# A change to a kernel

A Trainium2 kernel in Tile for eight cores. Each change is traced through the code before it is run; then its result is given, and at the end why.

## The inputs

From the reference program:

~~~python
kernel_name = 'mk_prb_d1_jaxref_r8_a74348'
~~~

The reference program's inputs, by name, type and shape, before any split over the cores:

~~~text
L0_attn_x: bfloat16 [8, 512, 128]
L0_attn_Wqkv: bfloat16 [384, 128]
L0_attn_bqkv: bfloat16 [384]
L0_attn_Wo: bfloat16 [128, 128]
L0_attn_bo: bfloat16 [128]
L0_ffn_Wqkv: bfloat16 [6, 128, 3072]
L0_ffn_q_scale: bfloat16 [6, 64]
L0_ffn_k_scale: bfloat16 [6, 64]
L0_ffn_Wo: bfloat16 [6, 1024, 128]
L0_ffn_ln_g: bfloat16 [6, 128]
L0_ffn_ln_b: bfloat16 [6, 128]
L0_ffn_W1: bfloat16 [6, 128, 682]
L0_ffn_b1: bfloat16 [6, 682]
L0_ffn_W2: bfloat16 [6, 341, 128]
L0_ffn_b2: bfloat16 [6, 128]
~~~

## The kernel

This version passes the check below. Parts that the changes do not touch are left out, as marked.

~~~python
import math
import numpy as np
import concourse.bass as bass
import concourse.tile as tile
from concourse import mybir
BF = mybir.dt.bfloat16
F32 = mybir.dt.float32
A = mybir.AluOpType
AF = mybir.ActivationFunctionType
NPBF = mybir.dt.np(BF)
# ... lines 11 to 16 stand in the diff
def _tables():
    half = np.arange(0, DH, 2, dtype=np.float64)
# ... lines 19 to 22 left out
    sc = base[None, :] ** ((t[:, None] - S // 2) / 16.0)
    cos, sin = np.cos(fr).T, np.sin(fr).T
    sc = sc.T
# ... lines 26 to 28 left out
def _masks():
# ... lines 30 to 34 left out
    full = np.broadcast_to(np.stack([m0, m1], 1)[:, None], (128, 4, 2, 64))
# ... lines 36 to 44 stand in the diff
    def __init__(self, caps):
        self.eng = {}
        self.slots = {k: [0.0] * n for k, n in caps.items()}
# ... lines 48 to 59 stand in the diff
            if len(fr) < n:
# ... lines 61 to 68 left out
        self.eng[op.eng] = t + op.cost
        op.end = t + op.cost + op.lat
# ... lines 71 to 73 left out
def kernel(tc, ins, outs):
# ... lines 75 to 87 left out
    for hg in range(4):
# ... lines 89 to 92 left out
    for hg in range(4):
# ... lines 94 to 97 left out
    with st:
        cst = st.enter_context(tc.tile_pool(name="cst", bufs=1))
        wp = st.enter_context(tc.tile_pool(name="wp", bufs=2))
        kp = st.enter_context(tc.tile_pool(name="kp", bufs=2))
        sb = st.enter_context(tc.tile_pool(name="sb", bufs=2))
# ... lines 103 to 109 stand in the diff
        def after(later, earlier):
            tc.add_manual_dep(later.ins, earlier.ins.name,
                              mybir.DependencyInfo(mybir.DependencyClass.NoSync, mybir.DependencyReason.DATA), reason="order")
        drp = st.enter_context(tc.tile_pool(name="drp", bufs=2, space=bass.MemoryType.DRAM))
# ... lines 114 to 120 left out
        ident = cst.tile([128, 128], BF, name="ident")
        nc.scalar.dma_start(ident[:], identD[:, :])
        wqkv, wo, w1, w2 = [], [], [], []
        Wq, Wod, W1d, W2d = ins["L0_ffn_Wqkv"], ins["L0_ffn_Wo"], ins["L0_ffn_W1"], ins["L0_ffn_W2"]
        def load_qkv(l, q):
            t = wp.tile([128, 3072], BF, name="wqkv_", tag="wqkv")
            for half in range(2):
                q.dma_start(t[:, 1024 * half:1024 * half + 1024].rearrange("p (h j) -> p h j", j=32),
                            Wq[l][:, 0:2048].rearrange("p (h x j) -> p x h j", x=2, j=32)[:, half])
# ... lines 130 to 136 stand in the diff
            q.dma_start(t[:], Wod[l].rearrange("(p r) d -> r p d", r=128))
            wo.append(t)
# ... lines 139 to 146 left out
        for i, src in ((0, qs), (2, ks)):
# ... lines 148 to 157 left out
        e4t = cst.tile([128, 32], BF, name="e4t")
        nc.sync.dma_start(e4t[:], e4D[:, :])
        bct = cst.tile([128, 4, 128], BF, name="bct")
        nc.sync.dma_start(bct[:], bcD[:, :, :])
        oht = cst.tile([128, 4, 32], BF, name="oht")
# ... lines 163 to 165 left out
        masks = cst.tile([128, 2, 512], BF, name="masks")
# ... lines 167 to 176 left out
        acc = cst.tile([128, HT], F32, name="acc")
        nc.vector.memset(acc[:], 0.0)
        acc_lo = cst.tile([128, HT], F32, name="acc_lo")
# ... lines 180 to 198 left out
        X = [cst.tile([128, S], F32, name=f"X{i}") for i in range(2)]
        xs = [cst.tile([128, S], BF, name=f"xs{i}") for i in range(2)]
        xnT = cst.tile([128, S], BF, name="xnT")
# ... lines 202 to 208 stand in the diff
        stt = sm.tile([128, 4, 6], F32, name="stt")
# ... lines 210 to 213 left out
        rs = cst.tile([128, 4], F32, name="rs")
# ... lines 215 to 221 stand in the diff
                nc.tensor.transpose(pt[:, 0:128], xn[:, c, :], identF[:])
                nc.vector.tensor_copy(X[0][:, 128 * c:128 * c + 128], pt[:, 0:128])
# ... lines 224 to 238 left out
        rt, w1g, b1p = [], [], []
        def prep_layer(l):
# ... lines 241 to 257 left out
            b1p.append(t)
        K = [kp.tile([128, 2, 4, 32 + S], BF, name="K", tag="K") for i in range(2)]
# ... lines 260 to 506 stand in the diff
                yield plo
                pl = gen.tile([128, 2, HT], F32, name="pl", tag="gen")
# ... lines 509 to 522 stand in the diff
                yield gt
                nc.scalar.preload_act_table_set("gelu_and_others")
# ... lines 525 to 535 stand in the diff
                    for m, (o_, n) in enumerate(MB):
                        nc.tensor.matmul(dst[m][0:n], lhsT=w1g[l][:, base + o_:base + o_ + n], rhs=xh[:], start=True, stop=True)
                gls, hd = [], []
# ... lines 539 to 545 stand in the diff
                pre = Op("ACT", 1.28)
# ... lines 547 to 557 left out
                o = Op("DVE", 0.8, [p2o], free=[p2o])
                yield o
# ... lines 560 to 566 stand in the diff
            for k in range(3):
                p = Op("PE", 0.11, alloc=("gen", 1))
                yield p
                pt = gen.tile([128, 128], BF, name="ptb", tag="gen")
# ... lines 571 to 577 stand in the diff
                nc.vector.tensor_copy(wqp[:, i, :, 0:8], wT[:, :, 8 * i:8 * i + 8])
            xv = xnT[:].rearrange("p (a g t) -> p g a t", g=4, t=32)
            qk = [cst.tile([128, 4, 16, 32], BF, name=f"qkm{i}") for i in range(2)]
            for i in range(2):
                for r8 in range(4):
                    p = Op("PE", 0.5, alloc=("gen", 1))
                    yield p
                    ps = gen.tile([128, 4, 128], F32, name="pmq", tag="gen")
# ... lines 586 to 607 left out
            for r4 in range(4):
# ... lines 609 to 611 left out
                for r in range(4):
                    for g in range(4):
                        nc.tensor.matmul(pt[32 * g:32 * g + 32, r, :], lhsT=wom[:, 4 * r4 + r, :], rhs=ident[:],
                                         start=True, stop=True, tile_position=(0, 32 * g), skip_group_check=True)
                yield Op("DVE", 0.6, [p], free=[p])
                nc.vector.tensor_copy(woT[:, 4 * r4:4 * r4 + 4, :], pt[:])
            bof = cst.tile([128, 1], F32, name="bof")
            nc.vector.tensor_copy(bof[:], bo[:])
            vals = cst.tile([128, 4, 16, 32], BF, name="vals")
            vflat = vals[:].rearrange("p a r t -> p a (r t)")
            ms.update(qk=qk, vm=vm, ones32=ones32, woT=woT, bof=bof, vals=vals, vflat=vflat)
            yield from main_loop(False)
        def safe_head(nd, a, g, qh):
            qk, vm, ones32 = ms["qk"], ms["vm"], ms["ones32"]
            for rb in range(2):
                s_ = gen.tile([128, 512], F32, name="pms2", tag="gen")
                r0 = 8 * qh + 4 * rb
                nc.tensor.matmul(s_[:], lhsT=qk[0][32 * g:32 * g + 32, a, r0:r0 + 4, :].rearrange("p r t -> p (r t)"),
                                 rhs=qk[1][32 * g:32 * g + 32, a].rearrange("p r t -> p (r t)"), start=True, stop=True, tile_position=(32 * g, 0))
                mx = sm.tile([128, 1], F32, name="mx", tag="mx")
# ... lines 632 to 643 stand in the diff
                                     start=(rb == 0 and b == 0), stop=False, tile_position=(0, 32 * g), skip_group_check=True)
                    nc.tensor.matmul(nd[32 * g:32 * g + 32, 1, 128 * rb:128 * rb + 128], lhsT=ones32[:], rhs=pe[:, b, :],
                                     start=False, stop=(rb == 1 and b == 3), tile_position=(0, 32 * g), skip_group_check=True)
        ms = {}
        def main_loop(safe):
            qk, vm, ones32, woT, bof, vals, vflat = (ms[k] for k in ("qk", "vm", "ones32", "woT", "bof", "vals", "vflat"))
            for a in range(4):
                for qh in range(2):
                    nd = pnd.tile([128, 2, 256], F32, name="nd", tag="nd")
                    lastn = None
                    pend = []
                    def numden():
# ... lines 656 to 658 left out
                        for j in range(2):
                            b = 2 * b2 + j
                            nc.tensor.matmul(nd[32 * g:32 * g + 32, 0, :], lhsT=vm[:, h, b, :], rhs=pe[:, j, :], start=(b == 0), stop=False,
                                             tile_position=(0, 32 * g), skip_group_check=True)
                            nc.tensor.matmul(nd[32 * g:32 * g + 32, 1, :], lhsT=ones32[:], rhs=pe[:, j, :], start=False, stop=(b == 3),
                                             tile_position=(0, 32 * g), skip_group_check=True)
                        return n
                    for g in range(4):
# ... lines 667 to 672 left out
                        for b2 in range(2):
# ... lines 674 to 676 left out
                            for j in range(2):
                                b = 2 * b2 + j
                                nc.tensor.matmul(s_[:, j, :], lhsT=qk[1][32 * g:32 * g + 32, a, 4 * b:4 * b + 4, :].rearrange("p r t -> p (r t)"),
# ... lines 680 to 686 stand in the diff
                                lastn = yield from numden()
                    while pend:
# ... lines 689 to 704 left out
            for g in range(4):
# ... lines 706 to 708 left out
                for r in range(16):
                    nc.tensor.matmul(pg[:], lhsT=woT[32 * g:32 * g + 32, r, :], rhs=vals[32 * g:32 * g + 32, :, r, :],
                                     start=(r == 0), stop=(r == 15), tile_position=(32 * g, 0))
                yield Op("DVE", 0.2, [p])
# ... lines 713 to 719 stand in the diff
                t = wp.tile([128, 8, S], BF, name="rt_", tag="rt")
                for k in range(2):
                    for half in range(2):
                        yield Op("DVE", 0.54)
                        nc.vector.tensor_scalar(t[:, 4 * k + half, :], tabs[:, 2 * k, :], vec[:, 2 * k + half, l:l + 1], None, A.mult)
                        nc.vector.tensor_scalar(t[:, 4 * k + 2 + half, :], tabs[:, 2 * k + 1, :], vec[:, 2 * k + half, l:l + 1],
                                                -1.0 if half else 1.0, A.mult, A.mult)
                rt.append(t)
                yield Op("DVE", 0.31, [d])
                t = wp.tile([128, 682], BF, name="w1g_", tag="w1g")
                nc.vector.tensor_scalar(t[:], w1[l][:], vec[:, 4, l:l + 1], None, A.mult)
                w1g.append(t)
                p = Op("PE", 0.5, [d], alloc=("gen", 1))
                yield p
                pb = gen.tile([128, 6], F32, name="pb", tag="gen")
                for m, (o, n) in enumerate(MB):
                    nc.tensor.matmul(pb[0:n, m:m + 1], lhsT=w1[l][:, o:o + n], rhs=lnb[:, l:l + 1], start=True, stop=True)
                    nc.tensor.matmul(pb[0:n, 3 + m:4 + m], lhsT=w1[l][:, NI + o:NI + o + n], rhs=lnb[:, l:l + 1], start=True, stop=True)
                yield Op("DVE", 0.3, [p], free=[p])
                t = wp.tile([128, 6], F32, name="b1p_", tag="b1p")
# ... lines 740 to 768 stand in the diff
                    pend[k] = next(streams[k])
                else:
                    pend[k] = next(streams[k])
            lock = None
# ... lines 773 to 782 stand in the diff
                    t = mg.start(pend[k])
# ... lines 784 to 802 stand in the diff
                    del streams[k], pend[k]
# ... lines 804 to 815 left out
        with tc.If(redo > 0, preferred_fallthrough_block=False):
# ... lines 817 to 819 left out
            for _ in main_loop(True):
                pass
# ... lines 822 to 829 stand in the diff
            lo = HT * hf
            nc.vector.tensor_tensor(attnT[:, lo:lo + HT], attnT[:, lo:lo + HT], X[0][:, lo:lo + HT], A.add)
# ... lines 832 to 835 left out
        every = [kp.tile([128, 8, 256], BF, name=f"every{i}", tag="K") for i in range(2)]
        with tc.collective(replica_groups=[list(range(8))], shared_outs=[every[0][:], every[1][:]], sems=2) as cc:
            for hf in range(2):
                cc.remote_dma_broadcast_einops(every[hf][:], mine[:, 2 * hf:2 * hf + 2, :].rearrange("p c d -> p (c d)"), remote_sem=cc.sems[hf], repeat="R p f -> S p R f")
            for hf in range(2):
                cc.wait_inc(cc.sems[hf], 16, acquire=[every[hf][:]])
        ov = out.rearrange("b (c p) d -> p b c d", p=128)
        for hf in range(2):
            for c in range(2):
                nc.sync.dma_start(ov[:, :, 2 * hf + c, :], every[hf][:].rearrange("p b (c d) -> p b c d", c=2)[:, :, c, :])
~~~

## The check

Each version is built for the chip and then run in the instruction-level simulator with its race detector on. The run must end, and the outputs must be finite and agree with the reference within bounds. A version can fail by a data race, a semaphore race, a deadlock, NaN or inf, wrong values, a read of memory that it has not written, or a refusal by the build. The simulator fills memory that was never written with NaN and refuses most reads of bytes that still belong to an earlier tile. Tile gives a tile its slot at its first write; tiles of one tag take their slots in the order in which the code first writes them, while other ready work may be reordered; a deadlock over slots is found when the kernel is built.

## Change 1, to the kernel above

~~~diff
--- before.py
+++ after.py
@@ -11,6 +11,8 @@
 DEPTH, NH, DH, S, D, NI = 6, 16, 64, 512, 128, 341
 MB = [(0, 128), (128, 128), (256, 85)]
 HT = 256
+MFRAC, BSTART = 1.5, 30
+BIAS = {"M": 0.3, "P": 0.6}
 LOG_LIM = 43.0
 def input_shard_spec():
     return {"L0_attn_x": (("core_a", "core_b", "hbm"), None, None)}
@@ -36,9 +38,9 @@
     first = np.broadcast_to(np.stack([mf, m1], 1)[:, None], (128, 4, 2, 64))
     return np.stack([full, first], 0).reshape(2, 128, 512).astype(NPBF)
 class Op:
-    def __init__(self, eng, cost, deps=(), alloc=None, free=(), lat=0.0, tbl=0):
+    def __init__(self, eng, cost, deps=(), alloc=None, free=(), lat=0.0, tbl=0, need=()):
         cost *= 0.65 if eng == "PE" else 1.0
-        self.eng, self.cost, self.deps, self.alloc, self.free, self.lat, self.tbl = eng, cost, deps, alloc, free, lat, tbl
+        self.eng, self.cost, self.deps, self.alloc, self.free, self.lat, self.tbl, self.need = eng, cost, deps, alloc, free, lat, tbl, need
         self.end = 0.0
 class Merger:
     SYNC = 0.15
@@ -48,12 +50,11 @@
     def ready(self, op):
         t = self.eng.get(op.eng, 0.0)
         for d in op.deps:
-            t = max(t, d.end + self.SYNC)
+            for e in d if isinstance(d, list) else (d,):
+                t = max(t, e.end + self.SYNC)
         return t
     def start(self, op):
-        t = self.eng.get(op.eng, 0.0)
-        for d in op.deps:
-            t = max(t, d.end + self.SYNC)
+        t = self.ready(op)
         if op.alloc:
             pool, n = op.alloc
             fr = sorted(self.slots[pool])
@@ -103,7 +104,7 @@
         sm = st.enter_context(tc.tile_pool(name="sm", bufs=1))
         gen = st.enter_context(tc.tile_pool(name="gen", bufs=6, space=PS))
         psm = st.enter_context(tc.tile_pool(name="psm", bufs=1, space=PS))
-        small = psm.tile([128, 2, HT], F32, name="small")
+        small = psm.tile([128, 4, 128], F32, name="small")
         pnd = st.enter_context(tc.tile_pool(name="pnd", bufs=1, space=PS))
         def act(*a, **k):
             return nc.scalar.activation(*a, **k)
@@ -130,7 +131,7 @@
             q.dma_start(t[:, 2048:3072], Wq[l][:, 2048:3072])
             wqkv.append(t)
         def load_rest(l, q):
-            t = wp.tile([128, 682], BF, name="w1_", tag="w1")
+            t = wp.tile([128, 682], BF, name="w1_", tag="w1", bufs=1)
             q.dma_start(t[:], W1d[l])
             w1.append(t)
             t = wp.tile([128, 8, 128], BF, name="wo_", tag="wo")
@@ -202,7 +203,7 @@
         for t in xs:
             nc.vector.memset(t[64:128, 0:1], 0.0)
         def load_xf():
-            t = sb.tile([128, 4, 128], F32, name="xf", tag="xf", bufs=2)
+            t = sb.tile([128, 4, 128], F32, name="xf", tag="raw00", bufs=2)
             nc.vector.tensor_copy(t[:], x_tok[:])
             return t
         xf = load_xf()
@@ -215,7 +216,7 @@
         nc.scalar.activation(rs[:], mv[:, :, 1], AF.Ln, bias=eps[:])
         nc.scalar.activation(rs[:], rs[:], AF.Exp, scale=-0.5)
         def init_x(xf):
-            xn = sb.tile([128, 4, 128], F32, name="xn", tag="xf", bufs=2)
+            xn = sb.tile([128, 4, 128], F32, name="xn", tag="raw00", bufs=2)
             for c in range(4):
                 nc.vector.tensor_scalar(xn[:, c, :], xf[:, c, :], mv[:, c, 0:1], rs[:, c:c + 1], A.subtract, A.mult)
                 pt = gen.tile([128, 512], F32, name="pt", tag="gen")
@@ -260,247 +261,244 @@
         for t in K:
             nc.gpsimd.memset(t[:, :, :, 0:32], 0.0)
         vnat_prev = {}
-        def safe_exp(dst, ss, hf):
+        def safe_exp(dst, ss, tg):
             for hg in range(4):
-                sT = sm.tile([128, 128], F32, name="sT", tag=f"lv{hf}")
+                sT = sm.tile([128, 128], F32, name="sT", tag="n2s" + tg)
                 nc.vector.tensor_copy(sT[:], ss[:, hg].rearrange("p j t -> p (j t)"))
                 pt = gen.tile([128, 128], F32, name="sTp", tag="gen")
                 nc.tensor.transpose(pt[:], sT[:], identF[:])
                 mx = sm.tile([128, 1], F32, name="mx", tag="mx")
                 nc.vector.tensor_reduce(mx[:], pt[:], mybir.AxisListType.X, A.max)
-                sh = sm.tile([128, 128], F32, name="sh", tag=f"dl{hf}")
+                sh = sm.tile([128, 128], F32, name="sh", tag="dl" + tg)
                 nc.vector.tensor_scalar(sh[:], pt[:], mx[:], None, A.subtract)
-                eb = sm.tile([128, 128], BF, name="eb", tag=f"xh{hf}")
+                eb = sm.tile([128, 128], BF, name="eb", tag="rc" + tg)
                 act(eb[:], sh[:], AF.Exp, scale=8.0)
                 p2 = gen.tile([128, 128], BF, name="eTp", tag="gen")
                 nc.tensor.transpose(p2[:], eb[:], ident[:])
                 nc.vector.tensor_copy(dst[:, hg].rearrange("p j t -> p (j t)"), p2[:])
-        def half_stream(hf, layers, safe=False):
+        events = set()
+        atts = {}
+        xdep = {0: [], 1: []}
+        vtok = {}
+        adep = [[], [], [], []]
+        def chunk_stream(hf, cc, layers, safe=False):
+            c = 2 * hf + cc
+            t0 = 128 * c
             lo = HT * hf
-            T = lambda n: f"{n}{hf}"
-            dx0 = []
+            T = lambda n: f"{n}{hf}{cc}"
+            H = lambda n: f"{n}h{hf}"
+            small_ = small[:, c, :]
             for l in layers:
-                xsl = xs[0]
                 Kt = K[l % 2]
-                Ks = Kt[:, :, :, 32 + lo:32 + lo + HT]
-                small_ = small[:, hf, :]
+                Ks = Kt[:, :, :, 32 + t0:160 + t0]
+                start = [("prep", l)] + ([("ffn", hf, l - 1)] if l else [])
+                kgate = [("sc", 3, l - 2)] if l > 1 else []
                 def table(k):
-                    return rt[l][:, k:k + 2, lo:lo + HT].unsqueeze(2).to_broadcast([128, 2, 4, HT])
-                raw, rb, m2t = {}, {}, {}
-                evs = {0: [], 1: []}
-                def project(kind, j):
-                    if j == 0:
-                        raw[kind] = sb.tile([128, 2, 4, HT], BF, name="raw", tag=T("raw"), bufs=2)
+                    return rt[l][:, k:k + 2, t0:t0 + 128].unsqueeze(2).to_broadcast([128, 2, 4, 128])
+                raw, rb, m2t, evs, nn, rbd, fin = {}, {}, {}, {}, {}, {}, {}
+                def project(kind):
+                    evs[kind] = []
+                    ps_ = []
                     for half in range(2):
-                        p = Op("PE", 0.43, dx0, alloc=("gen", 1))
+                        p = Op("PE", 0.43, xdep[hf], alloc=("gen", 1), need=start)
                         yield p
-                        ps = gen.tile([128, 2, HT], F32, name="psqk", tag="gen")
-                        for i in range(2):
-                            col = 1024 * half + 512 * kind + 128 * (2 * j + i)
-                            nc.tensor.matmul(ps[:, i, :], lhsT=wqkv[l][:, col:col + 128], rhs=xsl[:, lo:lo + HT], start=True, stop=True)
+                        if half == 0:
+                            raw[kind] = sb.tile([128, 2, 4, 128], BF, name="raw", tag=T("raw"), bufs=2)
+                        ps = gen.tile([128, 4, 128], F32, name="psqk", tag="gen")
+                        for hg in range(4):
+                            col = 1024 * half + 512 * kind + 128 * hg
+                            nc.tensor.matmul(ps[:, hg, :], lhsT=wqkv[l][:, col:col + 128], rhs=xs[0][:, t0:t0 + 128], start=True, stop=True)
+                        ps_.append((p, ps))
+                    for half, (p, ps) in enumerate(ps_):
                         e = Op("ACT", 0.48, [p], free=[p])
                         yield e
-                        act(raw[kind][:, half, 2 * j:2 * j + 2, :], ps[:], AF.Copy)
+                        act(raw[kind][:, half], ps[:], AF.Copy)
                         evs[kind].append(e)
-                def square(kind, j, out):
-                    q = Op("DVE", 0.6, evs[kind][2 * j:2 * j + 2])
+                def square(kind):
+                    q = Op("DVE", 0.6, evs[kind])
                     yield q
-                    sq = sb.tile([128, 2, 2, HT], BF, name="sq", tag=T("sq"), bufs=2)
-                    nc.vector.tensor_tensor(sq[:], raw[kind][:, :, 2 * j:2 * j + 2, :], raw[kind][:, :, 2 * j:2 * j + 2, :], A.mult)
+                    sq = sb.tile([128, 2, 4, 128], BF, name="sq", tag=T("s"), bufs=2)
+                    nc.vector.tensor_tensor(sq[:], raw[kind][:], raw[kind][:], A.mult)
                     n = Op("PE", 0.43, [q])
                     yield n
                     for half in range(2):
-                        for i in range(2):
-                            hg = 2 * j + i
-                            nc.tensor.matmul(small_[32 * hg:32 * hg + 32], lhsT=e4t[:], rhs=sq[:, half, i, :],
+                        for hg in range(4):
+                            nc.tensor.matmul(small_[32 * hg:32 * hg + 32], lhsT=e4t[:], rhs=sq[:, half, hg, :],
                                              start=(half == 0), stop=(half == 1), tile_position=(0, 32 * hg), skip_group_check=True)
-                    out.append(n)
-                def norm(kind, deps, out):
-                    o1 = Op("DVE", 0.33, deps)
+                    nn[kind] = n
+                def norm(kind):
+                    o1 = Op("DVE", 0.2, [nn[kind]])
                     yield o1
-                    n2s = sm.tile([128, HT], F32, name="n2s", tag=T("n2s"))
+                    n2s = sm.tile([128, 128], F32, name="n2s", tag=T("n2s"))
                     nc.vector.tensor_scalar(n2s[:], small_, 1e-24, None, A.max)
-                    o2 = Op("ACT", 0.31 + 0.05 + 0.31, [o1], tbl=1)
+                    o2 = Op("ACT", 0.42, [o1], tbl=1)
                     yield o2
                     act(n2s[:], n2s[:], AF.Ln)
-                    rc = sm.tile([128, HT], BF, name="rc", tag=T("rc"))
+                    rc = sm.tile([128, 128], BF, name="rc", tag=T("rc"))
                     act(rc[:], n2s[:], AF.Exp, scale=-0.5)
-                    out += [o2, rc]
-                def spread(kind, o2, rc, out):
-                    rb[kind] = sb.tile([128, 4, HT], BF, name="rb", tag=T("rb"), bufs=2)
-                    ps_ = []
-                    for j in range(2):
-                        p = Op("PE", 0.43, [o2], alloc=("gen", 1))
-                        yield p
-                        pb_ = gen.tile([128, 2, HT], F32, name="pb_", tag="gen")
-                        for i in range(2):
-                            nc.tensor.matmul(pb_[:, i, :], lhsT=bct[:, 2 * j + i, :], rhs=rc[:], start=True, stop=True)
-                        ps_.append((p, pb_))
-                    for j, (p, pb_) in enumerate(ps_):
-                        e = Op("ACT", 0.48, [p], free=[p])
-                        yield e
-                        act(rb[kind][:, 2 * j:2 * j + 2, :], pb_[:], AF.Copy)
-                        out.append(e)
-                qa = None
+                    nn[kind] = (o2, rc)
+                def spread(kind):
+                    o2, rc = nn[kind]
+                    p = Op("PE", 0.43, [o2], alloc=("gen", 1))
+                    yield p
+                    pb_ = gen.tile([128, 4, 128], F32, name="pb_", tag="gen")
+                    for hg in range(4):
+                        nc.tensor.matmul(pb_[:, hg, :], lhsT=bct[:, hg, :], rhs=rc[:], start=True, stop=True)
+                    e = Op("ACT", 0.48, [p], free=[p])
+                    yield e
+                    rb[kind] = sb.tile([128, 4, 128], BF, name="rb", tag=T("rb"), bufs=2)
+                    act(rb[kind][:], pb_[:], AF.Copy)
+                    rbd[kind] = e
                 def rot_mul(kind, o):
-                    r = Op("DVE", 1.13, evs[kind])
-                    yield r
+                    yield Op("DVE", 0.6, evs[kind], need=kgate)
                     nc.vector.tensor_tensor(o, raw[kind][:], table(4 * kind), A.mult)
-                    r = Op("DVE", 1.13)
-                    yield r
-                    m2t[kind] = sb.tile([128, 2, 4, HT], BF, name="m2", tag=T("m2"), bufs=1)
+                    yield Op("DVE", 0.6)
+                    m2t[kind] = sb.tile([128, 2, 4, 128], BF, name="m2", tag=T("s"), bufs=2)
                     nc.vector.tensor_tensor(m2t[kind][:], raw[kind][:], table(4 * kind + 2), A.mult)
                 def rot_add(kind, o):
-                    r = Op("DVE", 1.2)
-                    yield r
+                    yield Op("DVE", 0.66)
                     for half in range(2):
                         nc.vector.tensor_tensor(o[:, half], o[:, half], m2t[kind][:, 1 - half], A.add)
-                def rot_norm(kind, o, deps, out):
-                    r = Op("DVE", 1.13, deps)
+                def rot_norm(kind, o):
+                    r = Op("DVE", 0.6, [rbd[kind]])
                     yield r
-                    nc.vector.tensor_tensor(o, o, rb[kind][:].unsqueeze(1).to_broadcast([128, 2, 4, HT]), A.mult)
-                    out.append(r)
-                n2k, nk, n2q, nq, rbk, rbq, Kd, Qd = [], [], [], [], [], [], [], []
-                yield from project(1, 0)
-                yield from project(1, 1)
-                yield from square(1, 0, n2k)
-                yield from square(1, 1, n2k)
-                yield from norm(1, n2k, nk)
-                yield from project(0, 0)
+                    nc.vector.tensor_tensor(o, o, rb[kind][:].unsqueeze(1).to_broadcast([128, 2, 4, 128]), A.mult)
+                    fin[kind] = r
+                yield from project(1)
+                yield from square(1)
+                yield from project(0)
+                yield from norm(1)
                 yield from rot_mul(1, Ks)
-                yield from spread(1, nk[0], nk[1], rbk)
-                yield from project(0, 1)
-                yield from square(0, 0, n2q)
-                yield from square(0, 1, n2q)
-                yield from norm(0, n2q, nq)
+                yield from spread(1)
+                yield from square(0)
+                yield from norm(0)
                 yield from rot_add(1, Ks)
-                yield from rot_norm(1, Ks, rbk, Kd)
-                yield from spread(0, nq[0], nq[1], rbq)
-                qa = sb.tile([128, 2, 4, HT], BF, name="qa", tag=T("qa"), bufs=1)
+                yield from rot_norm(1, Ks)
+                events.add(("k", c, l))
+                qa = sb.tile([128, 2, 4, 128], BF, name="qa", tag=T("qa"), bufs=1)
                 yield from rot_mul(0, qa[:])
-                vns, vss, vd = [], [], []
-                for cc in range(HT // 128):
-                    c = lo // 128 + cc
-                    vn = sb.tile([128, 1024], BF, name="vn", tag=T("vn"), bufs=3)
-                    es = []
-                    for j in range(2):
-                        p = Op("PE", 0.43, dx0, alloc=("gen", 1))
-                        yield p
-                        pv = gen.tile([128, 512], F32, name="psv", tag="gen")
-                        nc.tensor.matmul(pv[:], lhsT=xsl[:, 128 * c:128 * c + 128],
-                                         rhs=wqkv[l][:, 2048 + 512 * j:2560 + 512 * j], start=True, stop=True)
-                        e = Op("ACT", 0.48, [p], free=[p])
-                        yield e
-                        act(vn[:, 512 * j:512 * j + 512], pv[:], AF.Copy)
-                        es.append(e)
-                    d = Op("POOL", 2.0, es, lat=2.0)
-                    yield d
-                    vs = sb.tile([128, 1024], BF, name="vs", tag=T("vs"), bufs=2)
-                    nc.gpsimd.dma_start(vs[32:128, :], vn[0:96, :])
-                    if c == 0:
-                        nc.gpsimd.memset(vs[0:32, :], 0.0)
-                    else:
-                        nc.gpsimd.dma_start(vs[0:32, :], vnat_prev[(l, c - 1)][96:128, :])
-                    vnat_prev[(l, c)] = vn
-                    vns.append(vn)
-                    vss.append(vs)
-                    vd.append(d)
+                yield from spread(0)
+                vn = sb.tile([128, 1024], BF, name="vn", tag=T("vn"), bufs=2)
+                es = []
+                for j in range(2):
+                    p = Op("PE", 0.43, xdep[hf], alloc=("gen", 1))
+                    yield p
+                    pv = gen.tile([128, 512], F32, name="psv", tag="gen")
+                    nc.tensor.matmul(pv[:], lhsT=xs[0][:, t0:t0 + 128],
+                                     rhs=wqkv[l][:, 2048 + 512 * j:2560 + 512 * j], start=True, stop=True)
+                    e = Op("ACT", 0.48, [p], free=[p])
+                    yield e
+                    act(vn[:, 512 * j:512 * j + 512], pv[:], AF.Copy)
+                    es.append(e)
+                vnat_prev[(l, c)] = vn
+                events.add(("v", c, l))
                 yield from rot_add(0, qa[:])
-                yield from rot_norm(0, qa[:], rbq, Qd)
-                pT = sb.tile([128, 2, 4, 4, 2, 64], BF, name="pT", tag=T("m2"), bufs=1)
+                yield from rot_norm(0, qa[:])
+                vd = Op("POOL", 2.0, es, lat=2.0, need=[("v", c - 1, l)] if c else [])
+                yield vd
+                vs = sb.tile([128, 1024], BF, name="vs", tag=T("s"), bufs=2)
+                nc.gpsimd.dma_start(vs[32:128, :], vn[0:96, :])
+                if c == 0:
+                    nc.gpsimd.memset(vs[0:32, :], 0.0)
+                else:
+                    nc.gpsimd.dma_start(vs[0:32, :], vnat_prev[(l, c - 1)][96:128, :])
+                pT = sb.tile([128, 4, 4, 2, 64], BF, name="pT", tag=T("pT"), bufs=1)
                 ex = []
-                for cc in range(2):
-                    c = lo // 128 + cc
-                    for gp in range(2):
-                        gs = (2 * gp, 2 * gp + 1)
-                        m = Op("PE", 0.86, alloc=("gen", 2))
-                        yield m
-                        sss = {}
-                        for g in gs:
-                            ss = gen.tile([128, 4, 2, 64], F32, name="ss", tag="gen")
-                            nc.tensor.matmul(ss[:].rearrange("p a b t -> p (a b t)"), lhsT=ident[:],
-                                             rhs=masks[:, 1 if c == 0 else 0, :], start=True, stop=False, skip_group_check=True)
-                            sss[g] = ss
-                        q = Op("PE", 0.95, Qd + Kd)
-                        yield q
-                        for hg in range(4):
-                            for j in range(2):
-                                k0 = 128 * c + 32 * j
-                                q0 = 128 * cc + 64 * j
-                                for half in range(2):
-                                    for g in gs:
-                                        nc.tensor.matmul(sss[g][:, hg, j, :], lhsT=Kt[32 * g:32 * g + 32, half, hg, k0:k0 + 128],
-                                                         rhs=qa[32 * g:32 * g + 32, half, hg, q0:q0 + 64],
-                                                         start=False, stop=(half == 1), tile_position=(32 * g, 0), skip_group_check=True)
-                        e = Op("ACT", 0.96, [q], free=[m], tbl=1)
-                        yield e
-                        for g in gs:
-                            if safe:
-                                safe_exp(pT[:, cc, g], sss[g], hf)
-                            else:
-                                act(pT[:, cc, g], sss[g][:], AF.Exp, scale=8.0)
-                        ex.append(e)
-                n = Op("PE", 0.86, ex)
+                for gp in range(2):
+                    gs = (2 * gp, 2 * gp + 1)
+                    m = Op("PE", 0.86, alloc=("gen", 2), need=[("k", c - 1, l)] if c else [])
+                    yield m
+                    sss = {}
+                    for g in gs:
+                        ss = gen.tile([128, 4, 2, 64], F32, name="ss", tag="gen")
+                        nc.tensor.matmul(ss[:].rearrange("p a b t -> p (a b t)"), lhsT=ident[:],
+                                         rhs=masks[:, 1 if c == 0 else 0, :], start=True, stop=False, skip_group_check=True)
+                        sss[g] = ss
+                    q = Op("PE", 0.95, [fin[0], fin[1]])
+                    yield q
+                    for hg in range(4):
+                        for j in range(2):
+                            k0 = t0 + 32 * j
+                            for half in range(2):
+                                for g in gs:
+                                    nc.tensor.matmul(sss[g][:, hg, j, :], lhsT=Kt[32 * g:32 * g + 32, half, hg, k0:k0 + 128],
+                                                     rhs=qa[32 * g:32 * g + 32, half, hg, 64 * j:64 * j + 64],
+                                                     start=False, stop=(half == 1), tile_position=(32 * g, 0), skip_group_check=True)
+                    e = Op("ACT", 0.96, [q], free=[m], tbl=1)
+                    yield e
+                    for g in gs:
+                        if safe:
+                            safe_exp(pT[:, g], sss[g], f"{hf}{cc}")
+                        else:
+                            act(pT[:, g], sss[g][:], AF.Exp, scale=8.0)
+                    ex.append(e)
+                events.add(("sc", c, l))
+                n = Op("PE", 0.6, ex)
                 yield n
                 for hg in range(4):
                     for g in range(4):
                         cg = 64 * (g % 2) + 32 * (g // 2)
-                        nc.tensor.matmul(small_[cg:cg + 32].rearrange("p (c t) -> p c t", c=2), lhsT=oht[:, hg, :], rhs=pT[:, :, g, hg].rearrange("p c j t -> p c (j t)"),
+                        nc.tensor.matmul(small_[cg:cg + 32], lhsT=oht[:, hg, :], rhs=pT[:, g, hg].rearrange("p j t -> p (j t)"),
                                          start=(hg == 0), stop=(hg == 3), tile_position=(0, cg), skip_group_check=True)
-                n = Op("DVE", 0.33, [n])
+                n = Op("DVE", 0.2, [n])
                 yield n
-                dl = sm.tile([128, HT], F32, name="dl", tag=T("dl"))
+                dl = sm.tile([128, 128], F32, name="dl", tag=T("dl"))
                 nc.vector.tensor_scalar(dl[:], small_, 2.0 ** 95, 2.0 ** -90, A.min, A.max)
-                a_ = Op("ACT", 0.26 + 0.05 + 0.4, [n], tbl=1)
+                a_ = Op("ACT", 0.5, [n], tbl=1)
                 yield a_
                 act(dl[:], dl[:], AF.Ln, scale=2.0 ** -32)
-                dx = sm.tile([128, HT], BF, name="dx", tag=T("dx"))
+                dx = sm.tile([128, 128], BF, name="dx", tag=T("dx"))
                 act(dx[:], dl[:], AF.Exp, scale=-1.0, bias=nb32[:])
-                if not safe:
-                    yield Op("DVE", 0.33, [a_])
-                    nc.vector.tensor_tensor(acc[:], acc[:], dl[:], A.max)
-                    nc.gpsimd.tensor_tensor(acc_lo[:], acc_lo[:], dx[:], A.add)
                 w = Op("SP", 0.55, [a_], lat=2.0)
                 yield w
-                dd = drp.tile([128, HT], BF, name="dd", tag=T("dd"))
+                dd = drp.tile([128, 128], BF, name="dd", tag=T("dd"))
                 nc.sync.dma_start(dd[:, :], dx[:])
                 r = Op("SP", 1.1, [w], lat=2.0)
                 yield r
-                rd = sb.tile([128, 2, 4, HT], BF, name="rd", tag=T("qa"), bufs=1)
+                rd = sb.tile([128, 2, 4, 128], BF, name="rd", tag=T("qa"), bufs=1)
                 for hh in range(2):
-                    src = dd[64 * hh:64 * hh + 64, :].rearrange("(o q x) t -> o q (x t)", o=1, q=2)[:, :, 0:4 * HT]
-                    nc.sync.dma_start(rd[64 * hh:64 * hh + 64].rearrange("p q a t -> p q (a t)"), src.to_broadcast([64, 2, 4 * HT]))
-                att = sb.tile([128, 8, HT], BF, name="att", tag=T("raw"), bufs=2)
+                    src = dd[64 * hh:64 * hh + 64, :].rearrange("(o q x) t -> o q (x t)", o=1, q=2)[:, :, 0:512]
+                    nc.sync.dma_start(rd[64 * hh:64 * hh + 64].rearrange("p q a t -> p q (a t)"), src.to_broadcast([64, 2, 512]))
+                if not safe:
+                    yield Op("DVE", 0.2, [a_])
+                    nc.vector.tensor_tensor(acc[:, 0:128], acc[:, 0:128], dl[:], A.max)
+                    nc.gpsimd.tensor_tensor(acc_lo[:, 0:128], acc_lo[:, 0:128], dx[:], A.add)
+                att = sb.tile([128, 8, 128], BF, name="att", tag=T("raw"), bufs=2)
                 ad = []
-                for cc in range(HT // 128):
-                    for j in range(2):
-                        p = Op("PE", 0.48, [r, vd[cc]], alloc=("gen", 1))
-                        yield p
-                        po = gen.tile([128, 4, 2, 64], F32, name="po", tag="gen")
-                        vt = vns[cc] if j else vss[cc]
-                        for hg in range(4):
-                            for q in range(2):
-                                for hh in range(2):
-                                    pair = 2 * hg + q
-                                    nc.tensor.matmul(po[64 * hh:64 * hh + 64, hg, q, :],
-                                                     lhsT=vt[:, 128 * pair + 64 * hh:128 * pair + 64 * hh + 64],
-                                                     rhs=pT[:, cc, 2 * q + hh, hg, j, :],
-                                                     start=True, stop=True, tile_position=(0, 64 * hh), skip_group_check=True)
-                        e = Op("DVE", 0.6, [p], free=[p])
-                        yield e
-                        t0 = 128 * cc + 64 * j
-                        nc.vector.tensor_tensor(att[:, :, t0:t0 + 64].rearrange("p (a q) t -> p q a t", q=2),
-                                                po[:].rearrange("p a q t -> p q a t"), rd[:, :, :, t0:t0 + 64], A.mult)
-                        ad.append(e)
-                pwo = Op("PE", 1.7, ad, alloc=("gen", 1))
+                for j in range(2):
+                    p = Op("PE", 0.48, [r, vd], alloc=("gen", 1))
+                    yield p
+                    po = gen.tile([128, 4, 2, 64], F32, name="po", tag="gen")
+                    vt = vn if j else vs
+                    for hg in range(4):
+                        for q in range(2):
+                            for hh in range(2):
+                                pair = 2 * hg + q
+                                nc.tensor.matmul(po[64 * hh:64 * hh + 64, hg, q, :],
+                                                 lhsT=vt[:, 128 * pair + 64 * hh:128 * pair + 64 * hh + 64],
+                                                 rhs=pT[:, 2 * q + hh, hg, j, :],
+                                                 start=True, stop=True, tile_position=(0, 64 * hh), skip_group_check=True)
+                    e = Op("DVE", 0.6, [p], free=[p])
+                    yield e
+                    nc.vector.tensor_tensor(att[:, :, 64 * j:64 * j + 64].rearrange("p (a q) t -> p q a t", q=2),
+                                            po[:].rearrange("p a q t -> p q a t"), rd[:, :, :, 64 * j:64 * j + 64], A.mult)
+                    ad.append(e)
+                atts[c] = att
+                adep[c][:] = ad
+                events.add(("att", c, l))
+                if cc == 0:
+                    continue
+                Xa, Xb = X[0], X[1]
+                pwo = Op("PE", 1.7, [adep[c - 1], adep[c]], alloc=("gen", 1),
+                         need=[("att", c - 1, l)] + ([("ffn", 1, l - 1)] if hf == 0 and l else []) + ([("ffn", 0, l)] if hf == 1 else []))
                 yield pwo
-                pw = gen.tile([128, HT], F32, name="pw", tag="gen")
-                for pair in range(8):
-                    nc.tensor.matmul(pw[:], lhsT=wo[l][:, pair, :], rhs=att[:, pair, :], start=(pair == 0), stop=(pair == 7))
-                Xa, Xb = X[0], X[1]
+                pw = gen.tile([128, 2, 128], F32, name="pw", tag="gen")
+                for k in range(2):
+                    for pair in range(8):
+                        nc.tensor.matmul(pw[:, k, :], lhsT=wo[l][:, pair, :], rhs=atts[2 * hf + k][:, pair, :], start=(pair == 0), stop=(pair == 7))
                 x1 = Op("DVE", 0.75, [pwo], free=[pwo])
                 yield x1
-                nc.vector.tensor_tensor(Xb[:, lo:lo + HT], pw[:], Xa[:, lo:lo + HT], A.add)
+                nc.vector.tensor_tensor(Xb[:, lo:lo + HT], pw[:].rearrange("p k t -> p (k t)"), Xa[:, lo:lo + HT], A.add)
                 xf_ = xs[1]
                 shift_copy(Xb, xf_, lo, lo + HT)
                 plo = Op("PE", 0.22, [x1], alloc=("gen", 1))
@@ -509,14 +507,14 @@
                 nc.tensor.matmul(pl[:, 0, :], lhsT=cen[:], rhs=xf_[:, lo:lo + HT], start=True, stop=True)
                 o = Op("ACT", 0.27, [plo])
                 yield o
-                sq2 = sm.tile([128, HT], BF, name="sq2", tag=T("sq2"))
+                sq2 = sm.tile([128, HT], BF, name="sq2", tag=H("sq2"))
                 act(sq2[:], pl[:, 0, :], AF.Square)
                 o = Op("PE", 0.22, [o])
                 yield o
                 nc.tensor.matmul(pl[:, 1, :], lhsT=o128[:], rhs=sq2[:], start=True, stop=True)
-                o = lvo = Op("ACT", 0.7, [o], tbl=1)
-                yield o
-                lv = sm.tile([128, HT], F32, name="lv", tag=T("lv"))
+                lvo = Op("ACT", 0.7, [o], tbl=1)
+                yield lvo
+                lv = sm.tile([128, HT], F32, name="lv", tag=H("lv"))
                 act(lv[:], pl[:, 1, :], AF.Ln, bias=eps[:])
                 act(lv[:], lv[:], AF.Exp, scale=-0.5)
                 gt = Op("ACT", 1.28, alloc=("gen", 3), tbl=1)
@@ -525,11 +523,11 @@
                 ph = [gen.tile([128, 2, HT], F32, name="ph", tag="gen") for _ in range(3)]
                 o = Op("DVE", 0.33, [lvo], free=[plo])
                 yield o
-                xh = sm.tile([128, HT], BF, name="xh", tag=T("xh"))
+                xh = sm.tile([128, HT], BF, name="xh", tag=H("xh"))
                 nc.vector.tensor_tensor(xh[:], pl[:, 0, :], lv[:], A.mult)
                 po_ = Op("PE", 1.28, [o])
                 yield po_
-                hT = sb.tile([128, 3, HT], BF, name="hT", tag=T("hT"), bufs=1)
+                hT = sb.tile([128, 3, HT], BF, name="hT", tag=H("hT"), bufs=1)
                 gate = [ph[0][:, 0, :], ph[0][:, 1, :], ph[1][:, 0, :]]
                 val = [ph[2][:, 0, :], ph[2][:, 1, :], ph[1][:, 1, :]]
                 for base, dst in ((NI, gate), (0, val)):
@@ -539,7 +537,7 @@
                 for m, (o_, n) in enumerate(MB):
                     g_ = Op("ACT", 0.36, [po_, gt])
                     yield g_
-                    gl = sm.tile([128, HT], BF, name="gl", tag=T("gl"), bufs=3)
+                    gl = sm.tile([128, HT], BF, name="gl", tag=H("gl"), bufs=3)
                     act(gl[0:n, :], gate[m][0:n], AF.Gelu, bias=b1p[l][0:n, 3 + m:4 + m])
                     gls.append(gl)
                     hd.append(g_)
@@ -560,7 +558,8 @@
                 nc.vector.scalar_tensor_tensor(Xa[:, lo:lo + HT], p2[:], vec[:, 6, l:l + 1], Xb[:, lo:lo + HT], A.add, A.add)
                 if l < DEPTH - 1:
                     shift_copy(Xa, xs[0], lo, lo + HT)
-                dx0 = [o]
+                xdep[hf] = [o]
+                events.add(("ffn", hf, l))
         attnT = cst.tile([128, S], F32, name="attnT")
         def main_attn():
             wT = cst.tile([128, 16, 24], BF, name="wT")
@@ -571,7 +570,7 @@
                 nc.tensor.transpose(pt[:], wm[:, k, :], ident[:])
                 yield Op("DVE", 0.2, [p], free=[p])
                 nc.vector.tensor_copy(wT[:].rearrange("p r c -> p (r c)")[:, 128 * k:128 * k + 128], pt[:])
-            wqp = cst.tile([128, 2, 16, 32], BF, name="wqp")
+            wqp = sb.tile([128, 2, 16, 32], BF, name="wqp", tag="raw11", bufs=2)
             nc.gpsimd.memset(wqp[:], 0.0)
             yield Op("DVE", 0.4)
             for i in range(2):
@@ -632,12 +631,12 @@
                 nc.vector.tensor_reduce(mx[:], s_[:], mybir.AxisListType.X, A.max)
                 nmx = sm.tile([128, 1], F32, name="nmx", tag="nmx")
                 nc.vector.tensor_scalar(nmx[:], mx[:], -1.0 / math.sqrt(8.0), None, A.mult)
-                ev = sb.tile([128, 4, 128], BF, name="pe", tag="pe", bufs=3)
+                ev = sb.tile([128, 4, 128], BF, name="pe", tag="pe", bufs=2)
                 act(ev[:].rearrange("p b k -> p (b k)"), s_[:], AF.Exp, scale=1.0 / math.sqrt(8.0), bias=nmx[:])
                 p2 = gen.tile([128, 4, 128], BF, name="eTm", tag="gen")
                 for b in range(4):
                     nc.tensor.transpose(p2[:, b, :], ev[:, b, :], ident[:])
-                pe = sb.tile([128, 4, 128], BF, name="pe", tag="pe", bufs=3)
+                pe = sb.tile([128, 4, 128], BF, name="pe", tag="pe", bufs=2)
                 nc.vector.tensor_copy(pe[:], p2[:])
                 for b in range(4):
                     nc.tensor.matmul(nd[32 * g:32 * g + 32, 0, 128 * rb:128 * rb + 128], lhsT=vm[:, 4 * a + g, b, :], rhs=pe[:, b, :],
@@ -680,7 +679,7 @@
                                                  rhs=qv, start=True, stop=True, tile_position=(32 * g, 0))
                             e = Op("ACT", 0.48, [p], free=[p], tbl=1)
                             yield e
-                            pe = sb.tile([128, 2, 256], BF, name="pe", tag="pe", bufs=3)
+                            pe = sb.tile([128, 2, 256], BF, name="pe", tag="pe", bufs=2)
                             act(pe[:], s_[:], AF.Exp, scale=1.0 / math.sqrt(8.0))
                             pend.append((g, h, b2, e, pe))
                             if len(pend) > 1:
@@ -713,7 +712,7 @@
                 nc.vector.tensor_scalar(attnT[:].rearrange("p (a g t) -> p g a t", g=4, t=32)[:, g], pg[:], bof[:], None, A.add)
         def prep_stream(layers):
             for l in layers:
-                d = Op("POOL", 8.0, lat=4.0)
+                d = Op("POOL", 8.0, lat=4.0, need=[("ffn", 1, l - 2)] if l > 1 else [("sc", 1, 0)] if l else [])
                 yield d
                 load_qkv(l, nc.gpsimd)
                 load_rest(l, nc.gpsimd)
@@ -740,29 +739,29 @@
                 for m, (o, n) in enumerate(MB):
                     nc.vector.tensor_tensor(t[0:n, m:6:3], pb[0:n, m:6:3], vec[0:n, 7 + m:13:3, l], A.add)
                 b1p.append(t)
+                events.add(("prep", l))
         prep_layer(0)
+        events.add(("prep", 0))
         mg = Merger({"gen": 6})
-        streams = {"A": half_stream(0, range(DEPTH)), "B": half_stream(1, range(DEPTH)), "M": main_attn(), "P": prep_stream(range(1, DEPTH))}
-        NL = 98
-        LAGN = NL // 2
+        names = ["A0", "A1", "B0", "B1"]
+        streams = {f"{'AB'[hf]}{cc}": chunk_stream(hf, cc, range(DEPTH)) for hf in range(2) for cc in range(2)}
+        streams["M"], streams["P"] = main_attn(), prep_stream(range(1, DEPTH))
         NM = 265
+        NT = 4 * 59 * DEPTH
         cnt = {k: 0 for k in streams}
+        done = [0]
         pend = {}
         held = {k: 0 for k in streams}
         def allowed(k):
-            n = cnt[k]
-            if held[k]:
+            if any(e not in events for e in pend[k].need):
+                return False
+            if held[k] or k in ("P",):
                 return True
-            bdone = "B" not in streams
-            if k == "A":
-                if n % NL == 0 and n > 0 and len(b1p) <= n // NL:
-                    return False
-                return bdone or n + 12 < cnt["B"] + NL
-            if k == "B":
-                return "A" not in streams or cnt["A"] >= (LAGN if n == 0 else n + 10)
             if k == "M":
-                return "A" not in streams or n * NL * (DEPTH - 2) <= cnt["A"] * NM
-            return bdone or (cnt["B"] >= NL * (len(b1p) - 1) and cnt["A"] > 60)
+                return cnt["M"] * NT * MFRAC <= done[0] * NM or done[0] > 0.9 * NT
+            if k[0] == "B" and cnt[k] == 0:
+                return cnt["A1"] >= BSTART
+            return True
         with tc.manual_schedule():
             for k in list(streams):
                 if k == "P":
@@ -773,10 +772,10 @@
             while streams:
                 best = None
                 want = {}
-                for k in "AB":
+                for k in names:
                     if k in streams and pend[k].alloc and allowed(k):
                         pool = pend[k].alloc[0]
-                        want[pool] = min(want.get(pool, (1e9, k)), (mg.ready(pend[k]), k))
+                        want[pool] = min(want.get(pool, (1e9, k, 0)), (mg.ready(pend[k]), k, pend[k].alloc[1]))
                 for k in streams:
                     if not allowed(k):
                         continue
@@ -784,19 +783,21 @@
                     if t is None or (pend[k].tbl and lock not in (None, k)):
                         continue
                     if pend[k].alloc and not held[k]:
-                        w, who = want.get(pend[k].alloc[0], (1e9, k))
-                        if who != k and w < t + (1.3 if k in "MP" else 0.0):
+                        pool, n = pend[k].alloc
+                        w, who, nw = want.get(pool, (1e9, k, 0))
+                        if who != k and len(mg.slots[pool]) - n < nw and w < t + (0.3 if k in "MP" else 0.0):
                             continue
-                    t += {"A": 0.6 if cnt["A"] - cnt["B"] > 50 else 0.0, "B": 0.0, "M": 0.3, "P": 0.6}[k]
+                    t += BIAS.get(k, 0.0)
                     if best is None or t < best[0]:
                         best = (t, k)
-                assert best is not None, (cnt, {k: (v.eng, v.alloc) for k, v in pend.items()}, mg.slots)
+                assert best is not None, (cnt, {k: (v.eng, v.alloc, v.need) for k, v in pend.items()}, mg.slots)
                 k = best[1]
                 mg.emit(pend[k])
-                if pend[k] .eng == "ACT" and pend[k].cost == 1.28:
+                cnt[k] += 1
+                done[0] += k in names
+                if pend[k].eng == "ACT" and pend[k].cost == 1.28:
                     lock = k if pend[k].alloc else None
                 held[k] += (1 if pend[k].alloc else 0) - len(pend[k].free)
-                cnt[k] += 1
                 try:
                     pend[k] = next(streams[k])
                 except StopIteration:
@@ -822,8 +823,8 @@
             for l in range(DEPTH):
                 for _ in prep_stream([l]):
                     pass
-                for hf in range(2):
-                    for _ in half_stream(hf, [l], safe=True):
+                for c in range(4):
+                    for _ in chunk_stream(c // 2, c % 2, [l], safe=True):
                         pass
         mine = cst.tile([128, 4, 128], BF, name="mine")
         for hf in range(2):
~~~

### Trace

1. Hunks in order.
- `MFRAC`, `BSTART`, `BIAS`: scheduling constants.
- `Op`, `Merger`: a `need` field; deps may be lists.
- `small`: [128, 4, 128] F32, same 2 KiB bank.
- `w1` gets `bufs=1`; `xf` and `xn` move to tag `raw00`.
- `safe_exp`: tags `n2s`, `dl`, `rc` per chunk.
- `half_stream` becomes `chunk_stream`: four 128-token streams; tag `s` holds `sq`, `m2`, `vs`; `pT` has its own tag; Wo and the FFN run only for `cc == 1`.
- `wqp` moves to tag `raw11`; `pe` drops to two slots.
- `prep_stream`, `allowed` and the picking loop change; the safe redo loops over four chunks.

2. `small` first. Chunk c owns `small[:, c, :]`, columns 128c to 128c+127, 512 B, so four chunks fill 2048 B, one bank. All chunks write the same quadrants with `start=(half == 0)`. The Trainium skill's PSUM page says a first matmul clears the bits of the whole bank on its quadrants, so could chunk 1's start break chunk 0's open group? The eight norm matmuls are traced after one yield, half 0 for four quadrants and then half 1, and no other stream can emit between them. The skill states that matmuls complete in program order. Data of closed groups is not cleared, only bits. The 16 `oht` matmuls are likewise one block. Other engines' reads of the bank are serialized by Tile's bank tracking.

3. Is each small result read before it is overwritten? Chunk order: K norm matmuls, `norm(1)` read, Q norm matmuls, `norm(0)` read, denominator matmuls, `dl` read. `square(0)` stands after `norm(1)`, and each chunk has its own columns. No overlap.

4. Tag `s`, two slots, 2048 B each: sq1, m2_1, sq0, m2_0, vs. sq0 takes sq1's slot after its matmuls; m2_0 comes after `rot_add(1)`; vs comes after sq0's matmuls. In the next layer sq1 takes m2_0's slot and m2_1 takes vs's, after the `po` matmuls. At most two are live.

5. Tag `raw{hf}{cc}`, two slots: raw[1], raw[0], att. att replaces raw[1], last read in `rot_mul(1)`. Chunk 0's att is read later by chunk 1's `pwo`. Can raw of layer l+1 overwrite it? `start` demands `("ffn", hf, l - 1)` on each projection, and that event comes after `pwo`, so its reader is already traced.

6. `wqp` in `raw11` deserves numbers. It is [128, 2, 16, 32] BF, 2048 B, equal to raw. M's budget: `cnt["M"] * 1416 * 1.5 <= done * 265`. The memset belongs to M's sixth op, count 5; M then holds a gen tile, so the last budget test before it is at count 4, done ≥ 33. The last of the eight `pmq` matmul blocks is count 21, done ≥ 169. B starts when A1 reaches 30, near done 60. In layer 0, A0 has 49 ops and A1 about 69, so B1's ninth op, the first write of raw[0], comes before done 169. Three `raw11` tiles then overlap in code order on two slots: wqp, raw[1], raw[0].

7. Does that block for ever? raw[0] needs wqp or raw[1] released. raw[1]'s last readers are the two multiplies of `rot_mul(1)`. They read raw[1], `table(4)` and `table(6)`, write K and m2, and depend neither on raw[0] nor on `norm(1)`. The m2 slot is the second of `s11`, free at that point. So these vector operations are ready while raw[0] waits, and since other ready work may pass a waiting first write, raw[1] gives up its slot. The same holds for att after `rot_mul(0)`. By layer 1 wqp is finished. The remaining risk is that `manual_schedule` holds each engine to code order: a vector op of another stream placed before `rot_mul(1)` might wait on scalar work behind raw[0]. No printed line settles that.

8. `raw00` with xf and xn: [128, 4, 128] F32 is 2048 B too. Both are read in `init_x`, traced before the streams as far as printed; the call itself is left out.

9. K halves. Chunk c reads tokens from 128c-32 to 128c+127. `("k", c - 1, l)` is required before the mask matmul, and scores follow in the same stream. Is K two layers back still needed? Chunk 1 at layer l has `ffn 0, l-1`; that needed `ffn 1, l-2`, which needed `att 2` and `att 3` of l-2. Chunk 3 is also named by `("sc", 3, l - 2)`. Column block 0:32 stays zero.

10. V halo: `vs[0:32]` reads `vnat_prev[(l, c - 1)][96:128]`, and `("v", c - 1, l)` is added after that write. Two vn slots: vn of l replaces l-2, whose neighbour has passed by the chain of step 9.

11. Residual order. `pwo` for half 0 needs `ffn 1, l-1`; for half 1 it needs `ffn 0, l`. Xb column 255 of layer l therefore survives until half 1 has read it. How `shift_copy` treats the boundary column is left out.

12. Shapes. `pw` has two sequential groups in one bank; group 0 closes before group 1 starts. `rd`: q=2, x=32, first 512 elements are four rows of 128, matching [64, 2, 512]. att's `(a q) t` is 4 by 2 by 64. `pT[:, g, hg]` flattens to 128 columns. acc uses columns 0:128 of a zeroed 256.

13. Prep. w1 with one slot: readers `w1g` and `pb` belong to the previous prep, traced before the next load. wqkv, wo, rt, w1g and b1p of l reuse l-2 behind `("ffn", 1, l - 2)`. Layer 1 takes second slots.

14. Slots in the merger. Four projections each holding one gen tile leave two of six, so some second half proceeds. `gt` needs three while `plo` holds one; step 11 lets only one half be in its FFN, and the others drain. Held streams skip the `want` test. Two `pe` slots suffice: `numden` consumes the older before a third write. In `safe_head`, ev dies at its transposes.

15. Space per partition: old halves 2 × 38912 = 77824 B, new chunks 4 × 20480 = 81920, up 4096. Freed: xf 4096, wqp 2048, pe 1024, w1 1364. It shrinks.

16. Safe path: layer by layer, chunks 0 to 3, so every event's producer is already traced; the shared tags have matching sizes.

17. Weighing. Nothing certain was found. The riskiest new access is wqp in `raw11`; it is closed by `rot_mul(1)`, which frees raw[1] without raw[0]. If strict engine order applies there, the first failure would be a slot deadlock at build. A pass is the likelier forecast, with that deadlock as the main alternative.

Verdict before the run: it passes the check (chance of passing: 60 in 100).

### Result

The version deadlocked.

~~~text
concourse.bass_interp.DeadlockException: Deadlock detected!
Tile every0_20855 (needed by I-20858, InstRemoteDMABroadcastHostgenTriggerAnt from kernel.py::838) is waiting for a slot of tag 'K' of pool 'kp' (bufs=2); all of that tag's slots are held by K_260, K_261.
Tile every1_20856 (needed by I-20858, InstRemoteDMABroadcastHostgenTriggerAnt from kernel.py::838) is waiting for a slot of tag 'K' of pool 'kp' (bufs=2); all of that tag's slots are held by K_260, K_261.
Tile raw_801 (needed by I-845, InstActivation from kernel.py::110) is waiting for a slot of tag 'raw11' of pool 'sb' (bufs=2); all of that tag's slots are held by raw_610, wqp_490.
If the tiles on a line above must be live at the same time, raise bufs= for their tag or give some of them another tag.
Core 0, ins I-866, InstActivation from kernel.py::110 deadlocked waiting for instruction I-845, InstActivation from kernel.py::110 to start in instruction I-866
Core 0, ins I-887, InstActivation from kernel.py::110 deadlocked waiting for instruction I-866, InstActivation from kernel.py::110 to start in instruction I-887
Core 0, ins I-915, InstTensorTensor from kernel.py::365 deadlocked waiting for instruction I-866, InstActivation from kernel.py::110 to complete in instruction I-915
Core 0, ins I-917, InstTensorTensor from kernel.py::354 deadlocked waiting for instruction I-915, InstTensorTensor from kernel.py::365 to start in instruction I-917
Core 0, ins I-919, InstTensorTensor from kernel.py::357 deadlocked waiting for instruction I-917, InstTensorTensor from kernel.py::354 to start in instruction I-919
Core 0, ins I-921, InstMatmult from kernel.py::346 deadlocked waiting for instruct
~~~

## Trying a fix

Step 7 names this risk. raw_801 needs the slot of wqp_490 or raw_610; I-845 therefore stops I-866, whose completion I-915 (rot_norm) awaits. I-917 and I-919 (rot_mul), likely raw_610's readers, follow I-915. wqp needs storage outside raw11, as before in cst.

~~~diff
--- before.py
+++ after.py
@@ -571,5 +571,5 @@
                 yield Op("DVE", 0.2, [p], free=[p])
                 nc.vector.tensor_copy(wT[:].rearrange("p r c -> p (r c)")[:, 128 * k:128 * k + 128], pt[:])
-            wqp = sb.tile([128, 2, 16, 32], BF, name="wqp", tag="raw11", bufs=2)
+            wqp = cst.tile([128, 2, 16, 32], BF, name="wqp")
             nc.gpsimd.memset(wqp[:], 0.0)
             yield Op("DVE", 0.4)
~~~

With wqp in cst, raw11 holds only its chunk's raw and att tiles, and each replacement is traced after the last reader of the tile it replaces. The merger's decisions stay the same. Returning 2048 B leaves step 15's total about 2388 B below the original. The xf and xn tiles in raw00 appear finished before the streams, though the call is left out. A hidden race or wrong value elsewhere remains possible but seems less likely than a pass. Chance of passing: 83 in 100.

The patched version passed the check.

The run confirms that `wqp` in `cst`, storage of its own outside `raw11`, removes the deadlock; the patched version was not run on a chip. The patch cures the fault for the check, adds no ordering and leaves the four chunk streams, pacing and other tag changes in place. It gives up only the 2048 B that sharing had saved. Whose multiplies I-917 and I-919 are, and where `init_x` is called, remain guesses at unprinted facts. The other hunks passed only together.

## Why change 1 failed

The deciding rule is that `tc.manual_schedule()` keeps each engine's issue order, so a first write that waits for its slot also stops later instructions on its engine. The message's chain of waits to start shows this. Before the change `wqp` lay in `cst`, so its lifetime could not hold a slot that `raw[0]` needed.

On a chip. The build stops while the instructions are being ordered, so no program exists and nothing reaches a chip.

The trace in hindsight. Step 7 went wrong. Step 6 had found the three tiles and the order correctly: 33 and 169 follow from `cnt["M"] * NT * MFRAC <= done[0] * NM` with NT = 1416 (33 at count 4, 169 taking two operations per `pmq` block), and the first `raw[0]` write is B1's ninth operation.

Step 7 then let `rot_mul(1)` overtake because it has no data dependence on `raw[0]`, applying the general freedom to reorder. The printed loop runs under `with tc.manual_schedule():`, and the Merger exists to fix one issue order, so queue neighbours in other streams had to be followed. Step 7 named this very possibility, then left it unsettled.

Step 17 called wqp closed by `rot_mul(1)` and ranked the deadlock second. The space figures of step 15 recount correctly; in the patched version `wqp` takes back its 2048 B and the total still shrinks, by 2388 B.

To carry over. When a long-lived tile joins a rotating tag under `tc.manual_schedule()`, count the tiles live at each first write, and follow the releasing reader through its engine's issue order, other streams' operations included, not through data dependences alone.
